# A change to a kernel

A Trainium2 kernel in raw Bass. Each change is traced through the code before it is run; then its result is given, and at the end why.

## The inputs

From the reference program:

~~~python
kernel_name = 'mk_conv_preact_d4_conv_nchw384_r2_eb9fee'
~~~

The reference program's inputs, by name, type and shape:

~~~text
x: float32 [2, 192, 64, 64]
L0_conv_w_qkv: float32 [576, 192]
L0_conv_w_dw3: float32 [576, 1, 3, 3]
L0_conv_w_dw5: float32 [576, 1, 5, 5]
L0_conv_w_dw7: float32 [576, 1, 7, 7]
L0_conv_w_pconv: float32 [576, 1728]
L0_conv_w_proj: float32 [192, 192]
L0_conv_temperature: float32 [8, 1, 1]
L0_conv_attn_scales: float32 [3]
L1_conv_w_qkv: float32 [576, 192]
L2_conv_W_proj: float32 [416, 192]
L2_conv_b_proj: float32 [416]
L2_conv_A_log: float32 [192, 16]
L2_conv_D: float32 [192]
L2_conv_dt_bias: float32 [192]
L2_conv_W_out: float32 [192, 192]
L2_conv_b_out: float32 [192]
L3_conv_w: float32 [192, 1, 7, 7]
L3_conv_b: float32 [192]
~~~

## The kernel

This version passes the check below. Parts that the changes do not touch are left out, as marked.

~~~python
import concourse.bass as bass
from concourse import mybir
from contextlib import ExitStack
F32 = mybir.dt.float32
BF16 = mybir.dt.bfloat16
F16 = mybir.dt.float16
ALU = mybir.AluOpType
ACT = mybir.ActivationFunctionType
AX = mybir.AxisListType.X
B, C, H, W = 2, 192, 64, 64
HW = H * W
HC = C // 2
# ... lines 13 to 17 left out
NT = 3
# ... lines 19 to 26 left out
SHIFTED = [0, 1, 2, 5, 6, 7]
# ... lines 28 to 32 left out
N_STATE = 16
CH = 1024
POOL_STATES = [2, 6, 10, 14]
VECTOR_STATES = [n for n in range(N_STATE) if n not in POOL_STATES]
class Arena:
    def __init__(self, mem, size):
        self.mem, self.size, self.at = mem, size, 0
    def take(self, *dims):
        n = 1
        for d in dims:
            n *= d
        v = self.mem[:, self.at:self.at + n]
        self.at += n
        assert self.at <= self.size, (self.at, self.size)
        if len(dims) == 2:
            v = v.rearrange("p (a b) -> p a b", a=dims[0])
        if len(dims) == 3:
            v = v.rearrange("p (a b c) -> p a b c", a=dims[0], b=dims[1])
        return v
    def take16(self, *dims, dt=BF16):
        n = 1
        for d in dims:
            n *= d
        v = self.mem[:, self.at:self.at + n // 2].bitcast(dt)
        self.at += n // 2
        assert self.at <= self.size
        if len(dims) == 2:
            v = v.rearrange("p (a b) -> p a b", a=dims[0])
        if len(dims) == 3:
            v = v.rearrange("p (a b c) -> p a b c", a=dims[0], b=dims[1])
        return v
# ... lines 64 to 81 left out
def build(nc, inp, out):
    with ExitStack() as ctx:
        SIZE = 53100
        mem = ctx.enter_context(nc.sbuf_tensor("mem", [128, SIZE], F32))
        ps = ctx.enter_context(nc.psum_tensor("ps", [128, 8, 512], F32))
        n_sem = [0]
# ... lines 88 to 93 stand in the diff
        def dram(name, shape):
            return nc.dram_tensor(name, shape, F32).ap()
        base_d = nc.dram_tensor("base_phases", [QKV, TAPROWS, PITCH], F16).ap()
        d_dram = nc.dram_tensor("depthwise_out", [3 * QKV, PHASES, 4 * BLOCKS], F16).ap()
        planes_d = nc.dram_tensor("l3_planes", [B, C, TAPROWS, 2 * PLANE], F16).ap()
        conv_d = dram("l3_conv", [B, C, HW])
        x2 = dram("x_after_1", [B, C, HW])
        xin = inp["x"].rearrange("b c h w -> b c (h w)")
        xout = out.rearrange("b c h w -> b c (h w)")
        ar = Arena(mem, SIZE)
# ... lines 104 to 114 left out
        ar = fresh()
        xt = ar.take(NT, HW)
# ... lines 117 to 121 left out
def group_norm(nc, sem, ar, ps, inp, layer, ident, xt, x_dram=None, dst=None, phased=None, apply=True,
# ... lines 123 to 134 left out
    (loaded, consts, stat_done, chain, averaged, rooted, ready, normed) = sem.norm
    steps = NT * 8 + NT + 1 + 4 + 7
    dst = xt if dst is None else dst
    L = layer
# ... lines 139 to 141 left out
    with nc.Block() as block:
        @block.sync
        def _(sp):
            if x_dram is not None:
                for t in range(NT):
                    for p0, b, c0, n in pieces(t):
                        sp.dma_start(xt[p0:p0 + n, t, :], x_dram[b, c0:c0 + n, :]).then_inc(loaded[t], 16)
            if L == 0:
                sp.dma_start(ident, inp["ident"]).then_inc(consts, 16)
            sp.dma_start(gm, inp["gmat"]).then_inc(consts, 16)
            if more_sp is not None:
                more_sp(sp)
        if more_pool is not None:
            @block.gpsimd
            def _(pool):
                more_pool(pool)
        @block.vector
        def _(dve):
            n = [steps * L]
            def step(ins):
                ins.then_inc(chain, 1)
                n[0] += 1
                dve.wait_ge(chain, n[0])
            for t in range(NT):
                if x_dram is not None:
                    dve.wait_ge(loaded[t], 16 * len(pieces(t)))
                for k in range(8):
                    last = nc.vector.bn_stats(stats[:, t * 8 + k, :], xt[:, t, 512 * k:512 * k + 512])
                    last.then_inc(chain, 1)
                    n[0] += 1
            dve.wait_ge(chain, n[0])
            for t in range(NT):
                ins = nc.vector.bn_aggr(mv[:, t, :], stats[:, t * 8:t * 8 + 8, :].rearrange("p a b -> p (a b)"))
                ins.then_inc(chain, 1)
                n[0] += 1
            dve.wait_ge(chain, n[0])
            step(nc.vector.tensor_tensor(sq[:, :, 0], mv[:, :, 0], mv[:, :, 0], ALU.mult))
# ... lines 179 to 181 left out
            step(nc.vector.tensor_tensor(msq, gst[:, :, 0], gst[:, :, 0], ALU.mult))
            step(nc.vector.tensor_tensor(var, gst[:, :, 1], msq, ALU.subtract))
# ... lines 184 to 187 left out
            step(nc.vector.tensor_tensor(sd, rs, rs, ALU.mult))
            step(nc.vector.tensor_tensor(sd, sd, var, ALU.mult))
            step(nc.vector.tensor_scalar(sd, sd, -0.5, 1.5, ALU.mult, ALU.add))
            step(nc.vector.tensor_tensor(rs, rs, sd, ALU.mult))
            step(nc.vector.tensor_tensor(nb, gst[:, :, 0], rs, ALU.mult))
            step(nc.vector.tensor_scalar(nb, nb, -1.0, None, ALU.mult))
            if phased is not None:
                for t in range(2):
                    for r in range(4):
                        o, x = by_phase(t, r)
                        nc.vector.tensor_scalar(o, x, rs[:, t:t + 1], nb[:, t:t + 1], ALU.mult, ALU.add).then_inc(normed[t], 1)
            elif apply:
                nc.vector.tensor_scalar(dst[:, 0], xt[:, 0], rs[:, 0:1], nb[:, 0:1], ALU.mult, ALU.add).then_inc(normed[0], 1)
                nc.vector.tensor_scalar(dst[:, 1], xt[:, 1], rs[:, 1:2], nb[:, 1:2], ALU.mult, ALU.add).then_inc(normed[1], 1)
        @block.tensor
        def _(pe):
            pe.wait_ge(consts, 16 * (L + 2))
            pe.wait_ge(stat_done, L + 1)
            for t in range(NT):
                last = linear(nc, ps[:, t, 0:2], gm[:, 0:192], gm[:, 192:384], 0, t, mv, 0, 2)
            last.then_inc(averaged, 1)
        @block.scalar
        def _(act):
            act.wait_ge(ready, L + 1)
            nc.scalar.activation(sd, var, ACT.Sqrt).then_inc(rooted, 1)
            act.wait_ge(chain, steps * (L + 1))
            if phased is not None:
                for r in range(4):
                    o, x = by_phase(2, r)
                    nc.scalar.activation(o, x, ACT.Identity, bias=nb[:, 2:3], scale=rs[:, 2:3]).then_inc(normed[2], 1)
            elif apply:
                nc.scalar.activation(dst[:, 2], xt[:, 2], ACT.Identity, bias=nb[:, 2:3],
                                     scale=rs[:, 2:3]).then_inc(normed[2], 1)
    return rs, nb
def layer0_depthwise(nc, sem, ar, ps, inp, xin, ident, base_d, d_dram):
    xn = ar.take(NT, HW)
    at = ar.at
    raw = ar.take(NT, HW)
    group_norm(nc, sem, ar, ps, inp, 0, ident, raw, x_dram=xin, phased=xn)
    ar.at = at
    NM, NSTB, NWIN = 5, 4, 3
    w = ar.take(3, QKV)
    stb = ar.take16(NSTB, 4, PITCH, dt=F16)
    ext = ar.take16(len(SHIFTED), 4, PITCH, dt=F16)
# ... lines 232 to 273 left out
    with nc.Block() as block:
        @block.sync
        def _(sp):
# ... lines 277 to 283 left out
            def store_shifted(m, g):
                if g in SHIFTED:
                    row = 32 + 4 * (g - 5) if g >= 5 else 44 + 4 * g
                    sp.wait_ge(ext_done, shifts_to(m, g))
                    sp.dma_start(base_d[128 * m:128 * m + width(m), row:row + 4, :].rearrange("c r n -> c (r n)"),
                                 ext[0:width(m), SHIFTED.index(g)].rearrange("p r n -> p (r n)")).then_inc(ext_stored[SHIFTED.index(g)], 16)
# ... lines 290 to 372 left out
        def _(act):
            def base(m, g):
                j = 8 * m + g
                for b in range(B):
# ... lines 377 to 380 left out
                    nc.scalar.copy(stb_part(m, g, 0, b), base_psum(m, b).rearrange("p (r n) -> p r n", r=4)).then_inc(base_hi, 1)
            def taps(n):
# ... lines 383 to 385 left out
                nc.scalar.copy(wh[n % 2][0:64 + TAPROWS, 0], w32[n % 2][0:64 + TAPROWS]).then_inc(w_hi, 1)
            def unit(n, k):
# ... lines 388 to 391 left out
                nc.scalar.copy(stg_part(n, k, 0), dw_psum(u)).then_inc(dw_hi, 1)
# ... lines 393 to 404 left out
        def _(pool):
            def shift(m, g):
                if g in SHIFTED:
                    pool.wait_ge(base_lo, 2 * (8 * m + g) + 2)
                    if m:
                        pool.wait_ge(ext_stored[SHIFTED.index(g)], 16 * m)
                    src, dst = grid(stb[0:width(m), (8 * m + g) % NSTB]), grid(ext[0:width(m), SHIFTED.index(g)])
                    if g >= 5:
                        src, dst = src[:, :, :, 0:7], dst[:, :, :, 1:8]
                    else:
                        src, dst = src[:, :, :, 1:8], dst[:, :, :, 0:7]
                    nc.gpsimd.tensor_copy(dst, src).then_inc(ext_done, 1)
            def split_taps(n):
                pool.wait_ge(w_hi, n + 1)
                q = slice(0, 64 + TAPROWS)
                nc.gpsimd.tensor_tensor(wh[n % 2][q, 1], w32[n % 2][q], wh[n % 2][q, 0], ALU.subtract).then_inc(w_lo, 1)
# ... lines 421 to 431 left out
        def _(dve):
            def base(m, g):
                for b in range(B):
                    dve.wait_ge(base_hi, 2 * (8 * m + g) + b + 1)
                    nc.vector.tensor_tensor(stb_part(m, g, 1, b), base_psum(m, b).rearrange("p (r n) -> p r n", r=4),
                                            stb_part(m, g, 0, b), ALU.subtract).then_inc(base_lo, 1)
            def unit(n, k):
                u = UPB * n + k
                dve.wait_ge(dw_hi, u + 1)
                nc.vector.tensor_tensor(stg_part(n, k, 1), dw_psum(u), stg_part(n, k, 0), ALU.subtract).then_inc(dw_lo, 1)
# ... lines 442 to 451 left out
def layer0_pointwise(nc, sem, ar, ps, inp, d_dram, gacc, vall):
# ... lines 453 to 456 left out
    ar.at = at
# ... lines 458 to 470 left out
    with nc.Block() as block:
        @block.sync
        def _(sp):
            sp.dma_start(pw32, inp["pw"]).then_inc(pw_loaded, 16)
            sp.wait_ge(pw_split, 1)
            for j in range(NJ):
                if j >= NSLOT:
                    sp.wait_ge(acc_done, 4 * (j - NSLOT + 1))
                src = d_dram[:, 2 * j:2 * j + 2, :].rearrange("c f n -> c (f n)")
                sp.dma_start(dbuf[:, j % NSLOT, 0:NK - 1], src[0:128 * (NK - 1)].rearrange("(k p) n -> p k n", p=128)
                             ).then_inc(d_loaded[j % NSLOT], 16)
                sp.dma_start(dbuf[0:64, j % NSLOT, NK - 1], src[128 * (NK - 1):3 * QKV]).then_inc(d_loaded[j % NSLOT], 16)
# ... lines 483 to 518 left out
        def _(dve):
            dve.wait_ge(pw_hi, 1)
            nc.vector.tensor_tensor(pw[:, 1], pw32, pw[:, 0], ALU.subtract).then_inc(pw_split, 1)
        @block.scalar
        def _(act):
            act.wait_ge(pw_loaded, 16)
            nc.scalar.copy(pw[:, 0], pw32).then_inc(pw_hi, 1)
            for i in range(NBLK):
                act.wait_ge(acc_done, i + 1)
                if i >= 2:
                    act.wait_ge(gram_sum, i - 1)
                bank = 2 * (i % 2)
                nc.scalar.copy(qkv[:, i % 2, 0:HALF], ps[:, bank, 0:HALF])
                nc.scalar.copy(qkv[:, i % 2, HALF:2 * C], ps[:, bank + 1, 0:2 * C - HALF])
                nc.scalar.copy(vall[:, PHASES * (i % 2) + i // 2, :], ps[:, bank + 1, 2 * C - HALF:HALF]).then_inc(qkv_out, 1)
            act.wait_ge(gram_sum, NBLK)
            for b in range(B):
                nc.scalar.copy(gacc[0:HC, 2 * b:2 * b + 2, 0:2 * HC], ps[0:HC, 4 + 2 * b, 0:4 * HC].rearrange("p (a c) -> p a c", a=2))
                nc.scalar.copy(gacc[0:HC, 2 * b:2 * b + 2, 2 * HC:3 * HC], ps[0:HC, 5 + 2 * b, 0:2 * HC].rearrange("p (a c) -> p a c", a=2))
def layer0_attention(nc, sem, ar, ps, inp, vall, ident, gacc, attn_w, xin, xt):
    x_loaded = sem("l0_x_loaded")
    attention(nc, sem, ar, ps, inp, ident, gacc, attn_w, 0, (xt, xin, x_loaded))
# ... lines 541 to 552 left out
    with nc.Block() as block:
        @block.sync
        def _(sp):
            sp.dma_start(wp[0:HC], inp["wproj0"]).then_inc(wp_loaded, 16)
# ... lines 557 to 585 left out
        def _(act):
            act.wait_ge(m_sum, 1)
            nc.scalar.copy(m0[0:HC], ps[0:HC, 0:BH, 0:C]).then_inc(m_out, 1)
            for i in range(NG):
                act.wait_ge(v_sum, i + 1)
                if i >= 2:
                    act.wait_ge(o_sum, i - 1)
                for h in range(2):
                    k = 2 * (i % 2) + h
                    ins = nc.scalar.copy(vs[0:HC, k, :].rearrange("p (n f) -> p f n", f=4),
                                         ps[0:HC, k, :].rearrange("p (f n) -> p f n", f=4))
                ins.then_inc(v_out, 1)
        @block.vector
        def _(dve):
            dve.wait_ge(x_loaded, 16 * 4)
            for i in range(NG):
                b, r, q, bank = i // 8, i // 2 % 4, i % 2, 4 + 2 * (i % 2)
                lo = 64 * b
                def part(v):
                    return v.rearrange("p (y r x f) -> p y r x f", y=16, r=4, x=8)[:, :, r, :, 4 * q:4 * q + 4]
                def summed(v):
                    return v.rearrange("p (y x f) -> p y x f", y=16, x=8)
                dve.wait_ge(o_sum, i + 1)
                nc.vector.tensor_tensor(part(xt[:, b, :]), summed(ps[:, bank, :]), part(xt[:, b, :]), ALU.add).then_inc(o_add, 1)
                nc.vector.tensor_tensor(part(xt[lo:lo + 64, 2, :]), summed(ps[lo:lo + 64, bank + 1, :]),
                                        part(xt[lo:lo + 64, 2, :]), ALU.add).then_inc(o_add, 1)
def attention(nc, sem, ar, ps, inp, ident, gacc, attn_w, layer, load=None):
# ... lines 613 to 628 left out
    eq = ar.take(BH * HD, HD)
    rank = ar.take(BH, HD)
    em = ar.take(BH, HD)
# ... lines 632 to 645 stand in the diff
    with nc.Block() as block:
        @block.sync
        def _(sp):
            sp.dma_start(bm[P_], inp["head_mask"]).then_inc(consts, 16)
            sp.dma_start(temp[P_], inp["temperature_rows"]).then_inc(consts, 16)
            sp.dma_start(scl[P_], inp["scales_rows"]).then_inc(consts, 16)
            sp.dma_start(tri[P_], inp["tri"]).then_inc(consts, 16)
            if load is not None:
                for t in range(NT):
                    for p0, b, c0, n in pieces(t):
# ... lines 656 to 690 stand in the diff
            step(V.tensor_reduce(a[P_], sc[P_].rearrange("p b (h j) -> p b j h", h=HH), AX, ALU.add))
            step(V.tensor_tensor(a[P_], a[P_], bc(rcp[P_, 0, :].unsqueeze(2), [HC, BH, HD]), ALU.mult))
            if layer == 0:
                step(V.tensor_tensor(a[P_].rearrange("p (b h) j -> p b h j", b=B), a[P_].rearrange("p (b h) j -> p b h j", b=B),
                                     bc(temp[P_].unsqueeze(1).unsqueeze(3), [HC, B, 2, HD]), ALU.mult))
            else:
                step(V.tensor_scalar(a[P_], a[P_], 1.0 / float(HW) ** 0.5, None, ALU.mult))
            step(V.tensor_reduce(mx[P_], a[P_], AX, ALU.max))
            V.tensor_tensor(em[P_], a[P_], bc(mx[P_].unsqueeze(2), [HC, BH, HD]), ALU.subtract).then_inc(centred, 1)
            if layer == 0:
                for b in range(BH):
                    ai = bc(a[P_, b, :].unsqueeze(2), [HC, HD, HD])
                    aj = bc(a[P_, b, :].unsqueeze(1), [HC, HD, HD])
                    cb, eb = cmp[P_, b * HD:(b + 1) * HD, :], eq[P_, b * HD:(b + 1) * HD, :]
                    step(V.tensor_tensor(cb, aj, ai, ALU.is_gt))
                    step(V.tensor_tensor(eb, aj, ai, ALU.is_equal))
# ... lines 707 to 713 stand in the diff
                    step(V.tensor_scalar(em[P_], rank[P_], float(top), None, ALU.is_lt))
                    step(V.tensor_tensor(em[P_], em[P_], e[P_], ALU.mult))
                else:
# ... lines 717 to 719 left out
                if layer == 0:
                    step(V.tensor_scalar(se[P_], se[P_], scl[P_, k:k + 1], None, ALU.mult))
                dst = wsum if k == 0 else em
                step(V.tensor_tensor(dst[P_], em[P_], bc(se[P_].unsqueeze(2), [HC, BH, HD]), ALU.mult))
                if k:
                    step(V.tensor_tensor(wsum[P_], wsum[P_], em[P_], ALU.add))
            for b in range(BH):
                step(V.tensor_tensor(attn_w[P_, b, :].rearrange("p (h j) -> p h j", h=HH),
                                     bc(wsum[P_, b, :].unsqueeze(1), [HC, HH, HD]),
                                     bc(bm[P_].unsqueeze(2), [HC, HH, HD]), ALU.mult))
def residual_block(nc, sem, ps, tag, xt, linear_of, x_from=None, x_to=None, xr=None, bias=None):
# ... lines 731 to 737 left out
        def _(sp):
            n_st = 0
            for i in range(NP):
                t, n0 = i // 2, (i % 2) * 2048
                if x_from is not None:
                    if i >= 2:
                        sp.wait_ge(added, 4 * (i - 1))
                    for p0, b, c0, n in pieces(t):
                        sp.dma_start(xr[p0:p0 + n, i % 2, :], x_from[b, c0:c0 + n, n0:n0 + 2048]).then_inc(loaded[i % 2], 16)
                if x_to is not None:
                    sp.wait_ge(added, 4 * (i + 1))
                    for p0, b, c0, n in pieces(t):
                        sp.dma_start(x_to[b, c0:c0 + n, n0:n0 + 2048], xt[p0:p0 + n, t, n0:n0 + 2048]).then_inc(stored, 16)
                        n_st += 1
            if n_st:
                sp.wait_ge(stored, 16 * n_st)
        @block.tensor
        def _(pe):
            for m in range(NP * 4):
                if m >= 8:
                    pe.wait_ge(added, m - 7)
                linear_of(ps[:, m % 8, :], m // 8, (m % 8) * 512).then_inc(summed, 1)
        @block.vector
        def _(dve):
            need = [0, 0]
            for m in range(NP * 4):
                i = m // 4
                if x_from is not None and m % 4 == 0:
                    need[i % 2] += 16 * len(pieces(i // 2))
                    dve.wait_ge(loaded[i % 2], need[i % 2])
                dve.wait_ge(summed, m + 1)
                o = xt[:, m // 8, (m % 8) * 512:(m % 8) * 512 + 512]
                x = o if x_from is None else xr[:, i % 2, (m % 4) * 512:(m % 4) * 512 + 512]
                if bias is None:
                    ins = nc.vector.tensor_tensor(o, ps[:, m % 8, :], x, ALU.add)
                else:
                    ins = nc.vector.scalar_tensor_tensor(out=o, in0=ps[:, m % 8, :], scalar=bias[:, m // 8:m // 8 + 1],
                                                         in1=x, op0=ALU.add, op1=ALU.add)
                ins.then_inc(added, 1)
def layer1(nc, sem, ar, ps, inp, xt_, x2, ident, gacc, attn_w):
    xn = ar.take(NT, HW)
    at = ar.at
    group_norm(nc, sem, ar, ps, inp, 1, ident, xt_, dst=xn)
    ar.at = at
    SRC = [0, 2, 1]
    NB = HW // 128
# ... lines 784 to 796 left out
    def parts(b):
# ... lines 798 to 800 left out
    with nc.Block() as block:
        @block.sync
        def _(sp):
            sp.dma_start(wqk[:, 0, :], inp["w1qk"][0:128, :]).then_inc(wload, 16)
            sp.dma_start(wqk[0:64, 1, :], inp["w1qk"][128:192, :]).then_inc(wload, 16)
            sp.dma_start(wv[0:HC], inp["w1v"]).then_inc(wload, 16)
        @block.tensor
        def _(pe):
            for k in range(NB + 1):
# ... lines 810 to 815 left out
                if k >= 1:
                    j = k - 1
                    pe.wait_ge(tout, j + 1)
                    for b in range(B):
                        for rb, x0, _, n in parts(b):
# ... lines 821 to 827 left out
            for b in range(B):
                for rb, _, c0, n in parts(b):
# ... lines 830 to 851 left out
        def _(act):
            for k in range(NB):
                act.wait_ge(tsum, k + 1)
                nc.scalar.copy(xt[:, k % 2, :], ps[:, k % 2, 0:2 * C]).then_inc(tout, 1)
            act.wait_ge(xxsum, 1)
            nc.scalar.copy(xx.rearrange("p (b r) c -> p b r c", b=B)[:, :, 0, :],
                           ps[:, 2, 0:2 * C].rearrange("p (b c) -> p b c", b=B)).then_inc(xxout, 1)
            nc.scalar.copy(xx.rearrange("p (b r) c -> p b r c", b=B)[0:64, :, 1, :],
                           ps[0:64, 3, 0:2 * C].rearrange("p (b c) -> p b c", b=B)).then_inc(xxout, 1)
            act.wait_ge(tts, 1)
            nc.scalar.copy(tt.rearrange("p (b r) c -> p b r c", b=B)[:, :, 0, :],
                           ps[:, 4:8, 0:2 * C].rearrange("p (b r) c -> p b r c", b=B)[:, :, 0, :])
            nc.scalar.copy(tt.rearrange("p (b r) c -> p b r c", b=B)[0:64, :, 1, :],
                           ps[0:64, 4:8, 0:2 * C].rearrange("p (b r) c -> p b r c", b=B)[:, :, 1, :]).then_inc(tto, 1)
            act.wait_ge(gsum, 1)
            nc.scalar.copy(gacc[0:HC, :, 0:2 * HC], ps[0:HC, 0:4, 0:2 * HC])
            nc.scalar.copy(gacc[0:HC, :, 2 * HC:3 * HC], ps[0:HC, 4:8, 0:HC])
    ar.at = at + 2 * 2 * C + B * 2 * C + 2 * 2 * C + B * 2 * 2 * C + 2 * C
    attention(nc, sem, ar, ps, inp, ident, gacc, attn_w, 1)
# ... lines 871 to 877 left out
    with nc.Block() as block:
        @block.tensor
        def _(pe):
            for bh in range(BH):
                ins = nc.tensor.transpose(ps[0:HC, 0, bh * HC:(bh + 1) * HC], attn_w[0:HC, bh, :], ident[0:HC, 0:HC])
            ins.then_inc(a_sum, 1)
            pe.wait_ge(a_out, 1)
            for b in range(B):
                for h in range(2):
                    nc.tensor.matmul(ps[:, 1 + b, h * HC:(h + 1) * HC], wv[0:HC, h, 0:128], awt[0:HC, 2 * b + h, :],
                                     start=(h == 0), stop=True, skip_group_check=True)
                    ins = nc.tensor.matmul(ps[64 * b:64 * b + 64, 3 + b, h * HC:(h + 1) * HC], wv[0:HC, h, 128:192],
                                           awt[0:HC, 2 * b + h, :], start=(h == 0), stop=True, skip_group_check=True)
            ins.then_inc(m_sum, 1)
        @block.scalar
        def _(act):
            act.wait_ge(a_sum, 1)
            nc.scalar.copy(awt[0:HC], ps[0:HC, 0, 0:BH * HC].rearrange("p (a c) -> p a c", a=BH)).then_inc(a_out, 1)
            act.wait_ge(m_sum, 1)
            nc.scalar.copy(ma, ps[:, 1:3, 0:C])
            for b in range(B):
                nc.scalar.copy(mc[64 * b:64 * b + 64], ps[64 * b:64 * b + 64, 3 + b, 0:C]).then_inc(m_out, 1)
# ... lines 900 to 913 left out
def layer2(nc, sem, ar, ps, inp, xt, x2, ident):
    xn = xt
    NPR = 2 * C + 64
    y = ar.take(NT, HW)
    woa = ar.take(C)
    woc = ar.take(C)
    cols = ar.take(16)
# ... lines 921 to 928 stand in the diff
    ring_at = ar.at
    zs, dxs = [z, xn[:, 0], xn[:, 1]], [dx, xn[:, 2]]
    ar.at = at
    w16 = [ar.take16(2, NPR, dt=F16) for _ in range(2)]
    x16 = [ar.take16(2 * NT, 512, dt=F16).rearrange("p (s t) n -> p s t n", s=2) for _ in range(2)]
    assert ar.at <= ring_at
    ar.at = ring_at
    stage = ar.take(NT * N_STATE * 128)
    parts = stage.bitcast(BF16).rearrange("p (a n) -> p a n", a=3)
# ... lines 938 to 943 stand in the diff
    sel_loaded = sem("l2_selector_loaded")
    selc = sem("l2_selector_ready")
    def load_weights(sp):
        sp.dma_start(stage[0:96], inp["sel2"]).then_inc(sel_loaded, 16)
        for dst, src in ((wst[:, 0], inp["w2a"]), (wst[:, 1], inp["w2c"]), (woa, inp["wo2a"]), (woc, inp["wo2c"]),
                          (cols[:, 0:15], inp["cols2"]), (na, inp["alog2"]), (bias_s, inp["bcbias2"])):
            sp.dma_start(dst, src).then_inc(loaded, 16)
# ... lines 951 to 955 left out
    group_norm(nc, sem, norm_at, ps, inp, 2, ident, xt, more_sp=load_weights, more_pool=convert_selector)
    WSCALE = 64.0
    NK2 = HW // 512
# ... lines 959 to 961 left out
    w_lo = sem("l2_weights_low_part")
    x_hi = sem("l2_x_high_part")
    x_lo = sem("l2_x_low_part")
# ... lines 965 to 970 stand in the diff
    sp_exp = sem("l2_softplus_exp")
    sp_ln = sem("l2_softplus_log")
    z_done = sem("l2_delta_ready")
    def softplus_half(eng, t, h, func, buf):
        zh = zs[t][:, 2 * CH * h:2 * CH * h + 2 * CH]
# ... lines 976 to 983 left out
    def finish_softplus(dve, t, h, buf):
        dve.wait_ge(sp_ln, 2 * t + h + 1)
        zh = zs[t][:, 2 * CH * h:2 * CH * h + 2 * CH]
        nc.vector.scalar_tensor_tensor(out=zh, in0=zh, scalar=0.0, in1=buf, op0=ALU.max, op1=ALU.add).then_inc(z_done, 1)
# ... lines 988 to 1002 stand in the diff
                if q < 8:
                    return
                k, i = (q - 8) // NOUT, (q - 8) % NOUT
                if i == 0:
                    pe.wait_ge(bc_out, k + 1)
# ... lines 1008 to 1012 left out
            for k in range(NK2):
# ... lines 1014 to 1016 left out
                def by_image(i, c0):
# ... lines 1018 to 1021 left out
                    for n, (a, xa) in enumerate(PASSES):
                        for b in range(B):
                            p = slice(64 * b, 64 * b + 64)
                            ins = nc.tensor.matmul(out[p], w16[a][p, 1, c0:c0 + 64], x[p, xa, 2], start=False, stop=(n == 2))
                    ins.then_inc(summed, 1)
                def two_tiles(i, c0):
# ... lines 1028 to 1030 left out
                    for n, (a, xa) in enumerate(PASSES):
                        for t in range(2):
                            p = slice(64 * t, 64 * t + 64)
# ... lines 1034 to 1051 left out
        def _(act):
            def high(k):
                if k >= 2:
                    act.wait_ge(summed, NOUT * (k - 1))
                nc.scalar.copy(x16[k % 2][:, 0], xn[:, :, 512 * k:512 * k + 512]).then_inc(x_hi, 1)
            def out(k, i, dst, bias):
                act.wait_ge(summed, NOUT * k + i + 1)
                nc.scalar.activation(dst[:, 512 * k:512 * k + 512], ps[:, (NOUT * k + i) % 8, :], ACT.Identity, bias=bias, scale=1.0 / WSCALE
# ... lines 1060 to 1066 left out
            for k in range(NK2):
# ... lines 1068 to 1074 left out
                if k + 2 < NK2:
# ... lines 1076 to 1084 left out
        def _(dve):
            V = nc.vector
            def low(k):
                if k >= 2:
                    dve.wait_ge(summed, NOUT * (k - 1))
                dve.wait_ge(x_hi, k + 1)
                V.tensor_tensor(x16[k % 2][:, 1], xn[:, :, 512 * k:512 * k + 512], x16[k % 2][:, 0], ALU.subtract).then_inc(x_lo, 1)
            def split_bc(k):
# ... lines 1093 to 1107 stand in the diff
            low(0)
            low(1)
            for t in range(NT):
                V.tensor_tensor(cols[:, 5 * t + 1:5 * t + 2], cols[:, 5 * t + 1:5 * t + 2], cols[:, 5 * t + 2:5 * t + 3], ALU.add).then_inc(prep, 1)
            dve.wait_ge(prep, NT + 1)
            V.tensor_scalar(na, na, -1.0, None, ALU.mult).then_inc(prep, 1)
            dve.wait_ge(selc, 1)
            for k in range(NK2):
                split_bc(k)
                if k + 2 < NK2:
                    low(k + 2)
# ... lines 1119 to 1146 stand in the diff
    def count(t, j, n):
        return N * NCH * t + N * j + n
    def vector_count(t, j, n):
        return len(VECTOR_STATES) * (j + NCH * t) + VECTOR_STATES.index(n) + 1
    def pool_count(t, j, n):
        return len(POOL_STATES) * (j + NCH * t) + POOL_STATES.index(n) + 1
    def wait_times_c(eng, t, j, n):
# ... lines 1154 to 1182 stand in the diff
                    pe.wait_ge(yadd, j + (NCH * t + 1))
                for a in range(2):
                    ins = nc.tensor.matmul(py[:, a, :], ident, hh[:, n % 4, 512 * a:512 * a + 512],
                                           start=(n % N == 0), stop=(n % N == N - 1))
                ins.then_inc(ysum, 1)
            def chunk(t, j, first=False):
                b_bcast(t, j, 0)
# ... lines 1190 to 1200 stand in the diff
                with pe.Fori(1 if t == 0 else 0, NCH) as j:
                    chunk(t, j)
            for n in (-2, -1):
                accumulate(NT - 1, NCH, n)
        @block.scalar
        def _(act):
            def keep_state(t, j, n):
                act.wait_ge(scan_done, count(t, j, n) + 3)
                nc.scalar.copy(hs[:, n:n + 1], hh[:, n % 4, CH - 1:CH]).then_inc(carried, 1)
# ... lines 1210 to 1212 left out
            def softplus(t, h, func):
                softplus_half(act, t, h, func, half_of(dxs[t % 2], h))
            def chunk(t, j, first=False, last=False):
                for n in range(N):
                    act.wait_ge(scan_done, count(t, j, n) + 1)
                    act.nop(nofuse=True)
                    decay = pb[n % 2] if n in POOL_STATES else halves(da[:, n % 2, :])
                    nc.scalar.activation(decay, halves(zs[t][:, bass.ds(j * CH, CH)]), ACT.Exp, scale=na[:, t, n:n + 1]
# ... lines 1221 to 1232 stand in the diff
                        if n == 4:
                            softplus(0, 1, ACT.Exp)
                        if n == 6:
# ... lines 1236 to 1251 left out
                keep_state(t, j, N - 1)
            for t in range(NT):
# ... lines 1254 to 1258 left out
                with act.Fori(1, NCH - 1) as j:
                    chunk(t, j)
                chunk(t, NCH - 1, last=True)
        @block.gpsimd
        def _(pool):
            for t in range(NT):
                for j in range(NCH):
                    if j % 2 == 0:
                        pool.wait_ge(dx_done, 2 * t + j // 2 + 1)
# ... lines 1268 to 1282 stand in the diff
                V.tensor_tensor(half_of(dxs[t % 2], h), half_of(zs[t], h), half_of(y[:, t], h), ALU.mult).then_inc(dx_done, 1)
            def product(t, j, n):
                dve.wait_ge(bsum, vector_count(t, j, n))
                V.tensor_tensor(pb[n % 2], pb[n % 2], halves(dxs[t % 2][:, bass.ds(j * CH, CH)]), ALU.mult).then_inc(dbx_done, 1)
            def scan(t, j, n, first):
                m = count(t, j, n)
                if n in POOL_STATES:
                    dve.wait_ge(dbx_pool, pool_count(t, j, n))
                else:
                    dve.wait_ge(dbx_done, vector_count(t, j, n))
                dve.wait_ge(exp_done, m + 1)
                dve.wait_ge(ysum, m + 1)
# ... lines 1295 to 1301 stand in the diff
                dve.wait_ge(yd_done, h)
                V.tensor_tensor(s, py, s, ALU.add).then_inc(yadd, 1)
            def chunk(t, j, first=False, last=False):
                for n in range(N):
# ... lines 1306 to 1308 left out
                    if n == 1 and first and t:
                        add_y(t, 0, halves(y[:, t - 1, HW - CH:HW]), 2 * t)
                    if n == 1 and not first:
                        add_y(t, j, halves(y[:, t, bass.ds((j - 1) * CH, CH)]), 2 * t + 1 + last)
                    if first and t == 0:
                        if n == 12:
                            finish_softplus(dve, 0, 1, half_of(dxs[0], 1))
                        if n == 14:
                            times_x(0, 1)
                    if last and t + 1 < NT:
                        if n in (11, 13):
                            finish_softplus(dve, t + 1, n // 13, half_of(dxs[(t + 1) % 2], n // 13))
# ... lines 1321 to 1323 left out
            for t in range(NT):
# ... lines 1325 to 1327 left out
                with dve.Fori(1, NCH - 1) as j:
                    chunk(t, j)
                chunk(t, NCH - 1, last=True)
            add_y(NT - 1, NCH, halves(y[:, NT - 1, HW - CH:HW]), 2 * NT)
    ar.at = ring_at
# ... lines 1333 to 1337 left out
def layer3(nc, sem, ar, ps, inp, xt, xout, planes_d, conv_d):
# ... lines 1339 to 1342 left out
    pl = ar.take16(2, TAPROWS * 2 * PLANE, dt=F16)
    cv = pl.rearrange("p a n -> p (a n)").bitcast(F32)[:, 0:NT * HW].rearrange("p (t n) -> p t n", t=NT)
    pl = pl.rearrange("p a (c r h n) -> p a c r h n", r=4, h=2, n=PLANE)
    wh = ar.take16(2, NB3 * WC, dt=F16)
    at = ar.at
    win = ar.take16(NW, BP, PITCH, dt=F16)
    end = ar.at
    ar.at = at
    w32 = [ar.take(3 * WC) for _ in range(2)]
    ar.at = max(ar.at, end)
    stg = ar.take(2, 4 * 256)
    tmp = ar.take(HW)
# ... lines 1355 to 1387 left out
    with nc.Block() as block:
        @block.sync
        def _(sp):
            sp.dma_start(bias, inp["b3"]).then_inc(bias_in, 16)
# ... lines 1392 to 1450 left out
        def _(act):
# ... lines 1452 to 1459 left out
            def taps(i):
                act.wait_ge(tap_in[i % 2], 16 * (i // 2 + 1))
                nc.scalar.copy(wh[0:64 + TAPROWS, 0, 3 * WC * i:3 * WC * (i + 1)], w32[i % 2][0:64 + TAPROWS]).then_inc(tap_hi, 1)
# ... lines 1463 to 1469 left out
            for n in range(NB3):
# ... lines 1471 to 1473 left out
                nc.scalar.copy(stg[:, n % 2, :].rearrange("p (t n) -> p t n", t=2), ps[:, bank(n):bank(n) + 2, :]).then_inc(conv_out, 1)
                act.wait_ge(conv_out, n + 1)
                for b in range(B):
                    dst = conv_d[b, CB * n:CB * n + CB].rearrange("(g j) (f n) -> (j f) g n", j=4, f=M3)
                    act.dma_start(dst, stg[:, n % 2, :].rearrange("p (g b n) -> p g b n", g=4, b=B)[:, :, b]).then_inc(conv_stored[n % 2], 16)
        @block.gpsimd
        def _(pool):
            def grid(v):
                return v.rearrange("p c r h (y x) -> p (c r h) y x", x=8)[:, :, 1:17]
            def taps(i):
                pool.wait_ge(tap_hi, i + 1)
                s = slice(3 * WC * i, 3 * WC * (i + 1))
                q = slice(0, 64 + TAPROWS)
                nc.gpsimd.tensor_tensor(wh[q, 1, s], w32[i % 2][q], wh[q, 0, s], ALU.subtract).then_inc(tap_lo, 1)
            for t in range(NT):
                pool.wait_ge(x_lo, 4 * (t + 1))
                pool.wait_ge(x_hi, 4 * (t + 1))
                k = t % 2
                nc.gpsimd.tensor_copy(grid(pl[:, k, 8:11])[:, :, :, 1:8], grid(pl[:, k, 5:8])[:, :, :, 0:7]).then_inc(shifted, 1)
                nc.gpsimd.tensor_copy(grid(pl[:, k, 11:14])[:, :, :, 0:7], grid(pl[:, k, 0:3])[:, :, :, 1:8]).then_inc(shifted, 1)
                taps(t)
            taps(3)
        @block.vector
        def _(dve):
# ... lines 1498 to 1512 left out
            for t in range(NT):
# ... lines 1514 to 1516 left out
                V.tensor_scalar(tmp, xt[:, t], rs[:, t:t + 1], nb[:, t:t + 1], ALU.mult, ALU.add).then_inc(x_norm, 1)
                dve.wait_ge(x_norm, t + 1)
                for r in range(4):
                    dve.wait_ge(x_hi, 4 * t + r + 1)
                    V.tensor_tensor(flat(main_rows(t, r, 1)), natural(tmp, r), flat(main_rows(t, r, 0)), ALU.subtract).then_inc(x_lo, 1)
# ... lines 1522 to 1539 left out
def layouts(v):
# ... lines 1541 to 1586 left out
    sel = np.zeros((3, 32, NT, N_STATE, 128), f)
# ... lines 1588 to 1618 left out
~~~

## The check

Each version is built for the chip and then run in the instruction-level simulator with its race detector on. The run must end, and the outputs must be finite and agree with the reference within bounds. A version can fail by a data race, a semaphore race, a deadlock, NaN or inf, wrong values, a read of memory that it has not written, or a refusal by the build. The simulator fills memory that was never written with NaN and refuses most reads of bytes that still belong to an earlier tile.

## Change 1, to the kernel above

~~~diff
--- before.py
+++ after.py
@@ -88,6 +88,9 @@
         def sem(name):
             n_sem[0] += 1
             return ctx.enter_context(nc.semaphore(f"{name}_{n_sem[0]}"))
+        sem.attention = [sem(n) for n in ("attn_consts", "attn_chain", "attn_square_sums", "attn_roots", "attn_k_diagonal",
+                                          "attn_k_broadcast", "attn_centred", "attn_exp")]
+        sem.attention_steps = [0]
         sem.norm = ([sem("norm_x_loaded") for _ in range(NT)], sem("norm_consts"), sem("norm_moments"),
                     sem("norm_vector_chain"), sem("norm_averaged"), sem("norm_rooted"), sem("norm_var_ready"),
                     [sem("norm_tile_done") for _ in range(NT)])
@@ -632,14 +635,7 @@
     se = ar.take(BH)
     wsum = ar.take(BH, HD)
     ar.at = at
-    consts = sem(f"attn{layer}_consts")
-    chain = sem(f"attn{layer}_chain")
-    sums = sem(f"attn{layer}_square_sums")
-    roots = sem(f"attn{layer}_roots")
-    diag_k = sem(f"attn{layer}_k_diagonal")
-    bcast = sem(f"attn{layer}_k_broadcast")
-    centred = sem(f"attn{layer}_centred")
-    exped = sem(f"attn{layer}_exp")
+    (consts, chain, sums, roots, diag_k, bcast, centred, exped) = sem.attention
     P_ = slice(0, HC)
     def bc(v, shape):
         return v.to_broadcast(shape)
@@ -656,35 +652,35 @@
                         sp.dma_start(load[0][p0:p0 + n, t, :], load[1][b, c0:c0 + n, :]).then_inc(load[2], 16)
         @block.tensor
         def _(pe):
-            pe.wait_ge(diag_k, 1)
+            pe.wait_ge(diag_k, layer + 1)
             nc.tensor.matmul(ps[P_, 0, 0:BH * HC], ones[P_, :], dg[P_].rearrange("p a c -> p (a c)"),
                              start=True, stop=True).then_inc(bcast, 1)
         @block.scalar
         def _(act):
-            act.wait_ge(sums, 1)
+            act.wait_ge(sums, layer + 1)
             nc.scalar.activation(nrm[P_], ssq[P_], ACT.Sqrt).then_inc(roots, 1)
-            act.wait_ge(centred, 1)
+            act.wait_ge(centred, layer + 1)
             nc.scalar.activation(e[P_], em[P_], ACT.Exp).then_inc(exped, 1)
         @block.vector
         def _(dve):
-            n = [0]
+            n = sem.attention_steps
             def step(ins):
                 ins.then_inc(chain, 1)
                 n[0] += 1
                 dve.wait_ge(chain, n[0])
             V = nc.vector
-            dve.wait_ge(consts, 64)
+            dve.wait_ge(consts, 64 * (layer + 1))
             step(V.memset(ones[P_], 1.0))
             idb = bc(ident[P_, 0:HC].unsqueeze(1), [HC, BH, HC])
             for x, lo in ((0, 0), (1, 2 * HC)):
                 step(V.tensor_tensor(tmp[P_], gacc[P_, :, lo:lo + HC], idb, ALU.mult))
                 step(V.tensor_reduce(ssq[P_, x, :], tmp[P_], AX, ALU.add))
             V.tensor_copy(rcp[P_], ssq[P_]).then_inc(sums, 1)
-            dve.wait_ge(roots, 1)
+            dve.wait_ge(roots, layer + 1)
             step(V.tensor_scalar(nrm[P_], nrm[P_], 1e-12, None, ALU.max))
             step(V.reciprocal(rcp[P_], nrm[P_]))
             V.tensor_tensor(dg[P_], idb, bc(rcp[P_, 1, :].unsqueeze(2), [HC, BH, HC]), ALU.mult).then_inc(diag_k, 1)
-            dve.wait_ge(bcast, 1)
+            dve.wait_ge(bcast, layer + 1)
             step(V.tensor_tensor(sc[P_], gacc[P_, :, HC:2 * HC], ps[P_, 0, 0:BH * HC].rearrange("p (a c) -> p a c", a=BH), ALU.mult))
             step(V.tensor_tensor(sc[P_].rearrange("p b (h j) -> p b h j", h=HH), sc[P_].rearrange("p b (h j) -> p b h j", h=HH),
                                  bc(bm[P_].unsqueeze(1).unsqueeze(3), [HC, BH, HH, HD]), ALU.mult))
@@ -707,7 +703,7 @@
                     step(V.tensor_tensor(eb, eb, tri[P_], ALU.mult))
                     step(V.tensor_tensor(cb, cb, eb, ALU.add))
                 step(V.tensor_reduce(rank[P_], cmp[P_].rearrange("p (b i) j -> p b i j", b=BH), AX, ALU.add))
-            dve.wait_ge(exped, 1)
+            dve.wait_ge(exped, layer + 1)
             parts = [HD // 2, HD * 2 // 3, HD * 3 // 4] if layer == 0 else [HD]
             for k, top in enumerate(parts):
                 if layer == 0:
@@ -921,8 +917,9 @@
     na = ar.take(NT, N_STATE)
     sel32 = ar.take(NT * N_STATE * 128 // 2)
     sel = sel32.bitcast(BF16).rearrange("p (a c) -> p a c", a=NT * N_STATE)
-    bc3 = ar.take16(2, HW)
+    b3 = ar.take16(HW)
     hs = ar.take(N_STATE)
+    bc_d = nc.dram_tensor("l2_bc", [B, 2 * N_STATE, HW], F32).ap()
     z = ar.take(HW)
     at = ar.at
     dx = ar.take(HW)
@@ -938,6 +935,7 @@
     wst = ar.take(2, NPR)
     bias_s = ar.take(1)
     full = ar.take(2, 512)
+    rest = ar.take(512)
     tmp0 = ar.take(2 * CH)
     ar.at = at
     loaded = sem("l2_weights")
@@ -965,6 +963,7 @@
     summed = sem("l2_products_in_psum")
     bc_out = sem("l2_bc_out")
     bcv = sem("l2_bc_chain")
+    bc_stored = sem("l2_bc_stored")
     moved = sem("l2_bc_moved")
     proj_out = sem("l2_products_out")
     sp_abs = sem("l2_softplus_abs")
@@ -988,15 +987,19 @@
     with nc.Block() as block:
         @block.sync
         def _(sp):
-            for h in range(2):
-                s = slice(2 * CH * h, 2 * CH * h + 2 * CH)
-                sp.wait_ge(bcv, 5 * 4 * (h + 1))
-                for part in range(3):
-                    for b in range(B):
-                        for x in range(2):
-                            sp.dma_start(bc3[32 * part + 16 * b:32 * part + 16 * b + 16, x, s],
-                                         parts[64 * b + 16 * x:64 * b + 16 * x + 16, part, s]).then_inc(moved, 16)
-            sp.wait_ge(moved, 16 * 24)
+            for k in range(NK2):
+                sp.wait_ge(bc_out, k + 1)
+                for b in range(B):
+                    sp.dma_start(bc_d[b, :, 512 * k:512 * k + 512], full[64 * b:64 * b + 2 * N_STATE, k % 2]).then_inc(bc_stored, 16)
+                if k % 4 == 3:
+                    s = slice(512 * (k - 3), 512 * (k + 1))
+                    sp.wait_ge(bcv, 5 * (k + 1))
+                    for part in range(3):
+                        for b in range(B):
+                            sp.dma_start(b3[32 * part + 16 * b:32 * part + 16 * b + 16, s],
+                                         parts[64 * b:64 * b + 16, part, s]).then_inc(moved, 16)
+            sp.wait_ge(bc_stored, 32 * NK2)
+            sp.wait_ge(moved, 16 * 12)
         @block.tensor
         def _(pe):
             def free(q):
@@ -1093,15 +1096,15 @@
                 s, f, n = slice(512 * k, 512 * k + 512), full[:, k % 2], 5 * k
                 dve.wait_ge(summed, NOUT * k + 1)
                 if k >= 2:
-                    dve.wait_ge(bcv, 5 * (k - 1))
+                    dve.wait_ge(bc_stored, 32 * (k - 1))
                 V.tensor_scalar(f, ps[:, NOUT * k % 8, :], 1.0 / WSCALE, bias_s, ALU.mult, ALU.add).then_inc(bc_out, 1)
                 dve.wait_ge(bc_out, k + 1)
                 V.tensor_copy(parts[:, 0, s], f).then_inc(bcv, 1)
                 for part in (1, 2):
                     dve.wait_ge(bcv, n + 2 * part - 1)
-                    V.tensor_tensor(f, f, parts[:, part - 1, s], ALU.subtract).then_inc(bcv, 1)
+                    V.tensor_tensor(rest, f if part == 1 else rest, parts[:, part - 1, s], ALU.subtract).then_inc(bcv, 1)
                     dve.wait_ge(bcv, n + 2 * part)
-                    V.tensor_copy(parts[:, part, s], f).then_inc(bcv, 1)
+                    V.tensor_copy(parts[:, part, s], rest).then_inc(bcv, 1)
             dve.wait_ge(loaded, 112)
             dve.wait_ge(w_hi, 1)
             V.scalar_tensor_tensor(out=w16[1], in0=wst, scalar=WSCALE, in1=w16[0], op0=ALU.mult, op1=ALU.subtract).then_inc(w_lo, 1)
@@ -1119,28 +1122,25 @@
             finish_softplus(dve, 0, 0, tmp0)
     ar.at = ring_at
     da = ar.take(2, CH)
-    dbx = ar.take(CH)
+    dbx = ar.take(2, CH)
     hh = ar.take(4, CH)
-    cs = ar.take(2, CH)
+    cs = ar.take(4, CH)
     dx_done = sem("l2_dx_ready")
     yd_done = sem("l2_skip_ready")
     bsum = sem("l2_b_broadcast")
-    csum = sem("l2_c_broadcast")
+    b_loaded = [sem("l2_pool_b_loaded") for _ in range(2)]
+    c_loaded = [sem("l2_c_loaded") for _ in range(4)]
     exp_done = sem("l2_decay")
     dbx_done = sem("l2_input")
     dbx_pool = sem("l2_input_pool")
-    bsum_pool = sem("l2_pool_b_broadcast")
-    b_copied = sem("l2_pool_b_copied")
     scan_done = sem("l2_scan")
     hc_pool = sem("l2_h_times_c")
-    c_copied = sem("l2_c_copied")
     ysum = sem("l2_y_accumulated")
     carried = sem("l2_state_carried")
     yadd = sem("l2_y_added")
     N = N_STATE
     NCH = HW // CH
     pb = [ps[:, 0:2, :], ps[:, 2:4, :]]
-    pc = ps[:, 4:6, :]
     py = ps[:, 6:8, :]
     def halves(v):
         return v.rearrange("p (a c) -> p a c", a=2)
@@ -1154,29 +1154,36 @@
         eng.wait_ge(hc_pool, count(t, j, n) + N + 1)
     def half_of(v, h):
         return v[:, 2 * CH * h:2 * CH * h + 2 * CH]
+    def pool_slot(n):
+        return POOL_STATES.index(n) % 2
     with nc.Block() as block:
+        @block.sync
+        def _(sp):
+            def spread(dst, row, t, j, done):
+                for h in range(2):
+                    b = t if t < 2 else h
+                    sp.dma_start(dst[64 * h:64 * h + 64], bc_d[b, row, j * CH:j * CH + CH].partition_broadcast(64)).then_inc(done, 16)
+            def load_b(m):
+                t, j, n = m // (N * NCH), m // N % NCH, m % N
+                if pool_count(t, j, n) > 2:
+                    sp.wait_ge(scan_done, m - 8 + 3)
+                spread(dbx[:, pool_slot(n)], n, t, j, b_loaded[pool_slot(n)])
+            load_b(POOL_STATES[0])
+            for m in range(N * NCH * NT):
+                t, j, n = m // (N * NCH), m // N % NCH, m % N
+                if m + 4 < N * NCH * NT and (m + 4) % N in POOL_STATES:
+                    load_b(m + 4)
+                if m >= 4:
+                    sp.wait_ge(hc_pool, m - 4 + N + 1)
+                spread(cs[:, n % 4], N + n, t, j, c_loaded[n % 4])
         @block.tensor
         def _(pe):
             def b_bcast(t, j, n):
                 pe.wait_ge(scan_done, count(t, j, n) + 1)
                 for a in range(2):
-                    ins = nc.tensor.matmul(pb[n % 2][:, a, :], sel[0:96, N * t + n, :], bc3[0:96, 0, bass.ds(j * CH + 512 * a, 512)],
+                    ins = nc.tensor.matmul(pb[n % 2][:, a, :], sel[0:96, N * t + n, :], b3[0:96, bass.ds(j * CH + 512 * a, 512)],
                                            start=True, stop=True)
                 ins.then_inc(bsum, 1)
-            def c_bcast(t, j, n):
-                pe.wait_ge(c_copied, count(t, j, n) + 1)
-                if n - 1 in [q - 2 for q in POOL_STATES]:
-                    pe.wait_ge(b_copied, pool_count(t, j, n + 1))
-                for a in range(2):
-                    ins = nc.tensor.matmul(pc[:, a, :], sel[0:96, N * t + n, :], bc3[0:96, 1, bass.ds(j * CH + 512 * a, 512)],
-                                           start=True, stop=True)
-                ins.then_inc(csum, 1)
-            def pool_b_bcast(t, j, n):
-                pe.wait_ge(c_copied, count(t, j, n))
-                for a in range(2):
-                    ins = nc.tensor.matmul(pc[:, a, :], sel[0:96, N * t + n, :], bc3[0:96, 0, bass.ds(j * CH + 512 * a, 512)],
-                                           start=True, stop=True)
-                ins.then_inc(bsum_pool, 1)
             def accumulate(t, j, n):
                 wait_times_c(pe, t, j, n)
                 if n == 0:
@@ -1190,11 +1197,8 @@
                 for n in range(N):
                     if n + 1 in VECTOR_STATES:
                         b_bcast(t, j, n + 1)
-                    c_bcast(t, j, n)
                     if n >= 2 or not first:
                         accumulate(t, j, n - 2)
-                    if n + 2 in POOL_STATES:
-                        pool_b_bcast(t, j, n + 2)
             for t in range(NT):
                 if t == 0:
                     chunk(0, 0, first=True)
@@ -1221,12 +1225,6 @@
                                          ).then_inc(exp_done, 1)
                     if n >= 1:
                         keep_state(t, j, n - 1)
-                    act.wait_ge(csum, count(t, j, n) + 1)
-                    wait_times_c(act, t, j, n - 2)
-                    nc.scalar.copy(halves(cs[:, n % 2, :]), pc).then_inc(c_copied, 1)
-                    if n + 2 in POOL_STATES:
-                        act.wait_ge(bsum_pool, pool_count(t, j, n + 2))
-                        nc.scalar.copy(halves(dbx), pc).then_inc(b_copied, 1)
                     if first and t == 0:
                         if n == 2:
                             softplus(0, 1, ACT.Abs)
@@ -1268,15 +1266,16 @@
                     for n in range(N):
                         m = count(t, j, n)
                         if n + 2 in POOL_STATES:
-                            pool.wait_ge(b_copied, pool_count(t, j, n + 2))
-                            nc.gpsimd.tensor_tensor(dbx, dbx, dxs[t % 2][:, bass.ds(j * CH, CH)], ALU.mult).then_inc(dbx_pool, 1)
+                            db = dbx[:, pool_slot(n + 2)]
+                            pool.wait_ge(b_loaded[pool_slot(n + 2)], 32 * ((pool_count(t, j, n + 2) + 1) // 2))
+                            nc.gpsimd.tensor_tensor(db, db, dxs[t % 2][:, bass.ds(j * CH, CH)], ALU.mult).then_inc(dbx_pool, 1)
                         pool.wait_ge(carried, m + 3)
-                        pool.wait_ge(c_copied, m + 2)
-                        nc.gpsimd.tensor_tensor(hh[:, n % 4, :], hh[:, n % 4, :], cs[:, n % 2, :], ALU.mult).then_inc(hc_pool, 1)
+                        pool.wait_ge(c_loaded[n % 4], 32 * (m // 4 + 1))
+                        nc.gpsimd.tensor_tensor(hh[:, n % 4, :], hh[:, n % 4, :], cs[:, n % 4, :], ALU.mult).then_inc(hc_pool, 1)
         @block.vector
         def _(dve):
             V = nc.vector
-            for s, k in ((scan_done, 2), (carried, 2), (ysum, 4), (c_copied, 1), (yadd, 1), (hc_pool, N)):
+            for s, k in ((scan_done, 2), (carried, 2), (ysum, 4), (yadd, 1), (hc_pool, N)):
                 dve.sem_inc(s, k)
             def times_x(t, h):
                 dve.wait_ge(z_done, 2 * t + h + 1)
@@ -1295,7 +1294,7 @@
                 if n == 0:
                     dve.wait_ge(carried, m + 2)
                 in_psum = pb[n % 2].rearrange("p a c -> p (a c)")
-                decay, drive = (in_psum, dbx) if n in POOL_STATES else (da[:, n % 2, :], in_psum)
+                decay, drive = (in_psum, dbx[:, pool_slot(n)]) if n in POOL_STATES else (da[:, n % 2, :], in_psum)
                 V.tensor_tensor_scan(hh[:, n % 4, :], decay, drive, 0.0 if first else hs[:, n:n + 1], ALU.mult, ALU.add).then_inc(scan_done, 1)
             def add_y(t, j, s, h):
                 dve.wait_ge(ysum, count(t, j, 0) + 4)
~~~

### Trace

1. Hunks in order.
 - `sem.attention` makes eight attention semaphores once, with the list `sem.attention_steps`; the attention waits become multiples of `layer + 1`.
 - Layer 2: `bc3` (2 x HW) becomes `b3` (HW), and a DRAM tensor `bc_d` [2, 32, 4096] and `rest` (512 words) are added.
 - A semaphore `bc_stored` is added. The sync queue stores `full` into `bc_d` and moves only the B rows of `parts` to `b3`. `split_bc` waits on `bc_stored` instead of `bcv`.
 - `dbx` gets two slots and `cs` four. `c_bcast`, `pool_b_bcast` and the scalar copies go, with `csum`, `c_copied`, `bsum_pool` and `b_copied`. A sync block with `spread` and `load_b` appears, using `b_loaded[2]` and `c_loaded[4]`. Pool and scan take the new slots.

2. Attention semaphores: does a layer 1 wait pass on layer 0 counts? Each layer issues four `consts` DMAs, 64 in all, and layer 0's 64 were waited for in full, so `64 * (layer + 1)` needs all four new ones. `sums`, `roots`, `diag_k`, `bcast`, `centred` and `exped` get one increment per layer. `chain` goes on from the list that holds its count: `n = sem.attention_steps`. The printed counts agree.

3. Space. The layer 2 tail before `ring_at` is y 12288, woa and woc 384, cols 16, na 48, sel32 3072, b3 2048, hs 16, z 4096, dx 4096, plus xt 12288: 38352 words. The ring is now da 2048 + dbx 2048 + hh 4096 + cs 4096 = 12288, so 50640. The staging set is 6144 + 896 + 1 + 1024 + 512 + 2048 = 10625, which is smaller. The old peak was 40400 + 10113 = 50513. Growth is 127 words against 53100; the prefix taken in lines 104 to 121 is left out, so the total cannot be formed, and the small growth gives no ground for a refusal.

4. `full` now has a DMA reader. Rows: `full[64 * b:64 * b + 2 * N_STATE, k % 2]` takes 16 B rows and 16 C rows, which agrees with the old `64 * b + 16 * x`. The values stay intact, because the residual now goes to `rest`. `rest` is written at part 1 after `bcv` reaches n + 1; its previous reader counted 5k, so that read is finished. The part 1 read of `full` counted n + 2 two trips before the slot is rewritten.

5. The question is whether the slot rewrite is ordered behind the store. Lines: vector `if k >= 2: dve.wait_ge(bc_stored, 32 * (k - 1))`, then `V.tensor_scalar(f, ...).then_inc(bc_out, 1)`; sync `sp.wait_ge(bc_out, k + 1)`, then two DMAs, each `.then_inc(bc_stored, 16)`.
 - k = 0: vector writes slot 0, bc_out = 1. Sync issues store 0, images 0 and 1.
 - k = 1: vector writes slot 1 with no wait on `bc_stored`, bc_out = 2. Sync issues store 1 straight away; no wait stands between it and store 0's completion.
 - k = 2: vector waits `bc_stored` >= 32 and rewrites slot 0. Four DMAs may now be in flight, worth 64.
 
 The two DMAs of store 1 can supply 32 while store 0 still reads slot 0; so can one DMA of each, or partial counts from all four.

6. Could the shared sync queue close this? The Trainium skill's DMA page says completion is not FIFO per issuing engine, that an intermediate count does not tell which bytes have landed, and that two in-flight DMAs on one semaphore can satisfy a threshold meant for the first: it asks for one semaphore per in-flight slot. The queue therefore gives no order.

7. Middle and last trips. At k = 4 the wait is 96 = stores 0 to 2, while store 3 may already be issued, as bc_out reached 4 at k = 3. The sync wait `sp.wait_ge(bcv, 5 * (k + 1))` at k = 3 comes after store 3 is issued and counts only vector work. At k = 7 the wait is 192 with store 6 possibly in flight, 224 possible. Every trip from k = 2 has a threshold below the total that can be outstanding. Only the end, `sp.wait_ge(bc_stored, 32 * NK2)`, needs all 256 and is sound. The suspicion holds: different increments can meet this wait.

8. `moved`: 2 x 3 x 2 = 12 DMAs, and only the full 192 is waited for. `bcv` at 20 and 40 covers the four finished pieces each time. Both counts are sound.

9. `c_loaded`, by contrast, is per slot. Load m waits `hc_pool` >= m - 4 + 17; the start value is 16, so product m - 4 is done, and that product waited for `c_loaded` in full. Value 32 * (m // 4 + 1): m = 0 gives 32, m = 4 gives 64, m = 191 gives 1536. Only one load pair per slot is open at a time.

10. `b_loaded`: states 2, 6, 10, 14 use slots 0, 1, 0, 1. Pool counts 1, 2, 3 need 32, 32, 64. The load for m = 10 waits `scan_done` >= 5, that is start 2 plus scans 0 to 2, so scan 2 has read slot 0. Sync reaches this at its m = 6, then needs `hc_pool` for m = 2, whose C row was issued at m = 2. No cycle appears. At m = 14 it loads m = 18, state 2 of the next chunk.

11. `spread`: t < 2 sends image t to both halves; t = 2 sends image h to partitions 64h on. It reads `bc_d` after the block whose sync stream waited for every store.

12. Removed scalar waits: exp writes `pb[n % 2]` or `da[:, n % 2, :]` after `scan_done` m + 1, which means scan m - 2 is done, and that scan was the last reader. `hh` is still held by `ysum` m + 1 in the scan. Banks 4 and 5 lose their users.

13. Weighing: the one finding is the partial wait on `bc_stored`. It is structural and does not depend on timing: store k - 1 and store k - 2 are unordered and feed one count. The same hole leaves the rewrite of `full[:, k % 2]` unordered with the DMA read, so a data race is the second name for it; the ambiguous wait comes first, at k = 2 of layer 2. The forecast is a semaphore race.

Verdict before the run: it fails with a semaphore race (chance of passing: 10 in 100).

### Result

The version failed with a semaphore race.

~~~text
SemaphoreRace: DVE (I-15986) waits for semaphore $194 l2_bc_stored_95 >= 32, which can be met by SP (I-15222) (incremented it to 16), SP (I-15223) (incremented it to 32) and also by SP (I-15225) (incremented it to 48), SP (I-15226) (incremented it to 64): on hardware the wait may pass after either.
~~~

## Trying a fix

Step 5 found this fault. The vector wait `l2_bc_stored_95 >= 32` is the k = 2 wait; SP increments to 16 and 32 belong to store 0, those to 48 and 64 to store 1. Each slot of `full` needs its own count; steps 9 and 10 clear the other slot counts.

~~~diff
--- before.py
+++ after.py
@@ -964,5 +964,5 @@
     bc_out = sem("l2_bc_out")
     bcv = sem("l2_bc_chain")
-    bc_stored = sem("l2_bc_stored")
+    bc_stored = [sem("l2_bc_stored") for _ in range(2)]
     moved = sem("l2_bc_moved")
     proj_out = sem("l2_products_out")
@@ -991,5 +991,5 @@
                 sp.wait_ge(bc_out, k + 1)
                 for b in range(B):
-                    sp.dma_start(bc_d[b, :, 512 * k:512 * k + 512], full[64 * b:64 * b + 2 * N_STATE, k % 2]).then_inc(bc_stored, 16)
+                    sp.dma_start(bc_d[b, :, 512 * k:512 * k + 512], full[64 * b:64 * b + 2 * N_STATE, k % 2]).then_inc(bc_stored[k % 2], 16)
                 if k % 4 == 3:
                     s = slice(512 * (k - 3), 512 * (k + 1))
@@ -999,5 +999,6 @@
                             sp.dma_start(b3[32 * part + 16 * b:32 * part + 16 * b + 16, s],
                                          parts[64 * b:64 * b + 16, part, s]).then_inc(moved, 16)
-            sp.wait_ge(bc_stored, 32 * NK2)
+            for done in bc_stored:
+                sp.wait_ge(done, 16 * NK2)
             sp.wait_ge(moved, 16 * 12)
         @block.tensor
@@ -1097,5 +1098,5 @@
                 dve.wait_ge(summed, NOUT * k + 1)
                 if k >= 2:
-                    dve.wait_ge(bc_stored, 32 * (k - 1))
+                    dve.wait_ge(bc_stored[k % 2], 32 * (k // 2))
                 V.tensor_scalar(f, ps[:, NOUT * k % 8, :], 1.0 / WSCALE, bias_s, ALU.mult, ALU.add).then_inc(bc_out, 1)
                 dve.wait_ge(bc_out, k + 1)
~~~

At k = 2 and 3 each slot needs 32, at k = 6 and 7 it needs 96: exactly its earlier stores. The next store on that slot follows `bc_out`, hence the wait. NK2 is 8, so each slot ends at 128 = `16 * NK2`. One more semaphore still leaves fewer than before the change, and no space is added. The remaining risk is a fault later in layer 2 that the stop hid, in the new row loads or the removed scalar waits. Chance of passing: 86 in 100.

The patched version passed the check.

The run confirms the per-slot count; the patched version was not run on a chip. The patch cures the fault: the rewrite of a `full` slot waits for that slot's own stores, while the other slot's store may still be in flight, so no overlap that is safe is given up. Passing shows that this race hid no second failure, but no run tested the other hunks alone.

## Why change 1 failed

The deciding rule is on the Trainium skill's DMA page: DMAs in flight together on one semaphore can meet a threshold meant for the first. Before the change only Vector read `full`, and the old `bcv` wait counted Vector's own steps. By that page a chip would be harmed too: `V.tensor_scalar(f, ...)` could overwrite a slot of `full` that a store still reads, putting wrong B or C rows in `bc_d` (not run).

The trace in hindsight. The forecast was right. Step 5 decided it, with step 6 giving the rule. Two details of these steps go too far for a chip. Each store DMA has 32 rows and is issued on the Sync queue, so by the Trainium skill's DMA page it runs on all 16 DMA engines. On each engine the increment of a later store lands after the earlier writes of that engine, so the two DMAs of store 1 cannot supply the whole 32 before store 0 is done, and neither can one whole DMA of each store before the other DMA of store 0 is done. The queue does give order within each ring, but none across the engines, so the way that remains is akin to the last of step 5: partial counts, from engines that run ahead of the others.

Step 12 is wrong in one clause. When state n - 2 is a Pool state, as at n = 4, scan m - 2 read its decay from `pb`, so the last reader of `da[:, n % 2, :]` was scan m - 4. The conclusion stands, because that scan is earlier still.

Step 4 holds in "its previous reader counted 5k, so that read is finished". The last reader of `rest` in trip k - 1 is the part 2 copy, the fifth `bcv` increment of that trip, so it brings the count to 5k, and n + 1 exceeds 5k.

Step 3 could not form the total, since the prefix lines are left out; the build did accept the space. The unordered rewrite of `full` named in step 13 is the same fault, which the slot wait removes. The patched version leaves the per-slot `c_loaded` and `b_loaded` waits of steps 9 and 10 untouched, so the simulator accepts them.

To carry over. When several DMAs count on one semaphore, compare each wait's threshold with the total of all increments that can be issued by then. An increment that the wait does not count is safe if it is ordered after the wait or after the increments that the wait counts. If it is ordered after neither, give each slot its own semaphore or add the missing order.
